# A change to a kernel

A Trainium2 kernel in raw Bass. Each change is traced through the code before it is run; then its result is given, and at the end why.

## The inputs

From the reference program:

~~~python
kernel_name = 'mk_lm_tower_d2_tok_ids2048_r4_48239a'
~~~

The reference program's inputs, by name, type and shape:

~~~text
x: int32 [8, 256]
L0_tok_Wq: float32 [4, 512, 128]
L0_tok_Wk: float32 [4, 512, 128]
L0_attn_Wr: float32 [2048, 512]
L0_attn_Wk: float32 [2048, 512]
L0_attn_Wv: float32 [2048, 512]
L0_attn_Wo: float32 [512, 2048]
L0_attn_time_decay: float32 [16, 128]
L0_attn_time_first: float32 [16, 128]
L0_attn_time_mix_k: float32 [1, 1, 512]
L0_attn_time_mix_v: float32 [1, 1, 512]
L0_attn_time_mix_r: float32 [1, 1, 512]
L0_ffn_w1: float32 [2048, 512]
L0_ffn_b1: float32 [2048]
L0_ffn_w2: float32 [512, 2048]
L0_ffn_b2: float32 [512]
L1_attn_Wq: float32 [512, 2048]
L1_attn_Wk: float32 [512, 2048]
L1_attn_Wv: float32 [512, 2048]
L1_attn_Wo: float32 [2048, 512]
L1_ffn_lut: float32 [16]
L1_ffn_gate_idx: int32 [1376, 512]
L1_ffn_up_idx: int32 [1376, 512]
L1_ffn_down_idx: int32 [512, 1376]
~~~

## The kernel

This version passes the check below. Parts that the changes do not touch are left out, as marked.

~~~python
from contextlib import ExitStack
import concourse.bass as bass
from concourse import mybir
ALU = mybir.AluOpType
ACT = mybir.ActivationFunctionType
AX = mybir.AxisListType
F32 = mybir.dt.float32
F16 = mybir.dt.float16
BF16 = mybir.dt.bfloat16
I32 = mybir.dt.int32
I16 = mybir.dt.int16
P = 128
B, S, D = 8, 256, 512
KT = D // P
NTOK = B * S
NT = NTOK // P
CH = 512
NC = NTOK // CH
TPC = CH // P
LAYERS = 4
# ... lines 21 to 23 left out
PW = 2048
EPS = 1e-5
SCALE = float(P) ** -0.5
RG = 2
# ... lines 28 to 45 left out
C_MR, C_MK, C_MV, C_DECAY, C_FIRST, C_B1, C_LUT = 0, 4, 8, 12, 28, 44, 60
N_PAR = 76
K_ID, K_MASK, K_IOTA, K_ROW, K_PET, K_PE = 0, 128, 256, 260, 772, 1796
N_CONST = K_PE + 2 * D
PASSES = ((0, 0), (0, 1), (1, 0))
def build(nc, a):
    with ExitStack() as ctx:
        def sb(name, shape, dt):
            return ctx.enter_context(nc.sbuf_tensor(name, shape, dt))
        def sem(name):
            return ctx.enter_context(nc.semaphore(name))
        h = sb("h", [P, NT, D], F32)
        planes = sb("planes", [P, 6, KT * NTOK], F16)
        wa = sb("wa", [P, 16384], F16)
        stg = sb("stg", [P, 2, PW], F32)
        ident = sb("ident", [P, P], F32)
        identb = sb("identb", [P, P], BF16)
        maskb = sb("maskb", [P, P], BF16)
        par = sb("par", [P, N_PAR], F32)
        mixc = sb("mixc", [P, 12], F32)
# ... lines 66 to 68 left out
        lutx = sb("lutx", [P, 8], I32)
        stat = sb("stat", [P, TPC, 6], F32)
        mv = sb("mv", [P, NT, 2], F32)
        rstd = sb("rstd", [P, NT], F32)
        half = sb("half", [P, TPC], F32)
        wsum = sb("wsum", [P, 8], F32)
        wsc = sb("wsc", [P, 8], F32)
# ... lines 76 to 79 left out
        ps = ctx.enter_context(nc.psum_tensor("ps", [P, 8, 512], F32))
        dec_dram = a["glu_dec"]
        def w32(at, n):
            return work[:, at:at + n]
        def w16(at, n):
            return work[:, at:at + n // 2].bitcast(F16)
# ... lines 86 to 106 stand in the diff
        to_ps, to_hi, to_free = sem("to_ps"), sem("to_hi"), sem("to_free")
        tow_done = sem("tow_done")
        ln_stat, ln_rstd, ln_x_ready, ln_T, ln_hi, ln_done = (sem(x) for x in ("ln_stat", "ln_rstd", "ln_x_ready", "ln_T", "ln_hi", "ln_done"))
        mix_tmp, mix_y, mix_hi, mix_lo = sem("mix_tmp"), sem("mix_y"), sem("mix_hi"), sem("mix_lo")
        r_ps, k2_ps, v_ps = sem("r_ps"), sem("k2_ps"), sem("v_ps")
        r_sb, k_sb, kv_sb, scan_done, s_sb, o32_sb, o_hi, o_lo = (sem(x) for x in ("r_sb", "k_sb", "kv_sb", "scan_done", "s_sb", "o32_sb", "o_hi", "o_lo"))
        wo_ps, wo_acc = sem("wo_ps"), sem("wo_acc")
        idx_in, dec_out = sem("idx_in"), sem("dec_out")
        par_cur = sem("par_cur")
        h_ps, g32, g_hi, g_lo = sem("h_ps"), sem("g32"), sem("g_hi"), sem("g_lo")
        mv_ps, mv_hi, mv_lo, mo_ps, mo_hi, mo_lo, mw_ps, mw_acc = (sem(x) for x in ("mv_ps", "mv_hi", "mv_lo", "mo_ps", "mo_hi", "mo_lo", "mw_ps", "mw_acc"))
        ga_ps, up_ps, silu_sb, prod_sb, gl_hi, gl_lo = (sem(x) for x in ("ga_ps", "up_ps", "silu_sb", "prod_sb", "gl_hi", "gl_lo"))
        out_sem = sem("out_sem")
        tick = sem("tick")
        te, ve, se, ge = nc.tensor, nc.vector, nc.scalar, nc.gpsimd
        def wait_apart(eng, which, value):
            eng.wait_ge(which, value)
            eng.sem_inc(tick, 1)
# ... lines 125 to 131 left out
        def halves(slot, piece, n=PW):
            at = piece * 2 * PW
            return [slot[:, at:at + n], slot[:, at + PW:at + PW + n]]
        def pe_project(u, bank, done, w, x):
            for kt in range(KT):
                for n, (i, j) in enumerate(PASSES):
                    mm = te.matmul(ps[:, bank, :], w(i, kt), x(j, kt), start=(kt == 0 and n == 0),
                                   stop=(kt == KT - 1 and n == 2))
            mm.then_inc(done, 1)
        def pe_scores(pe, u):
            pe.wait_ge(q_split, u + 1)
            pe.wait_ge(k_split, u + 1)
            for b in range(2):
# ... lines 145 to 152 left out
                mm = te.matmul(second[:, P:S], identb[:, :], maskb[:, :], start=False, stop=True)
            mm.then_inc(scored, 1)
        def pe_transpose_probs(pe, u):
            pe.wait_ge(probs, u + 1)
            for b in range(2):
                for i in range(3):
                    at = b * 384 + i * P
                    mm = te.transpose(ps[:, 4 + b, i * P:i * P + P], prob[:, at:at + P], ident[:, :])
            mm.then_inc(pT_ps, 1)
        def act_q(act, u):
            act.wait_ge(q_ps, u + 1)
            se.activation(qs[0], ps[:, 0, :], ACT.Copy, scale=SCALE).then_inc(q_hi, 1)
        def act_k(act, u):
            act.wait_ge(k_ps, u + 1)
            se.activation(ks[0], ps[:, 1, :], ACT.Copy).then_inc(k_hi, 1)
        def dve_q(dve, u):
            dve.wait_ge(q_hi, u + 1)
            ve.scalar_tensor_tensor(qs[1], ps[:, 0, :], SCALE, qs[0], ALU.mult, ALU.subtract).then_inc(q_split, 1)
        def dve_k(dve, u):
            dve.wait_ge(k_hi, u + 1)
            ve.tensor_tensor(ks[1], ps[:, 1, :], ks[0], ALU.subtract).then_inc(k_split, 1)
        def dve_max(dve, u):
            dve.wait_ge(scored, u + 1)
            ve.tensor_reduce(nmax[:, 0:2], ps[:, 2, 0:S].rearrange("p (b k) -> p b k", b=2), AX.X, ALU.max, negate=True)
            ve.tensor_reduce(nmax[:, 2:4], ps[:, 3, :].rearrange("p (b k) -> p b k", b=2), AX.X, ALU.max, negate=True).then_inc(row_max, 1)
        def act_exp(act, u):
            act.wait_ge(row_max, u + 1)
            for b in range(2):
                se.activation(prob[:, b * 384:b * 384 + P], ps[:, 2, b * P:b * P + P], ACT.Exp,
                              bias=nmax[:, b:b + 1], accum_out=rsum[:, b:b + 1])
                last = se.activation(prob[:, b * 384 + P:b * 384 + 384], ps[:, 3, b * S:b * S + S], ACT.Exp,
                                     bias=nmax[:, 2 + b:3 + b], accum_out=rsum[:, 2 + b:3 + b])
            last.then_inc(exps, 1)
        def dve_norm(dve, u):
# ... lines 187 to 189 left out
            for b in range(2):
                x = prob[:, b * 384:b * 384 + P]
                ve.tensor_scalar(x, x, rinv[:, b:b + 1], None, ALU.mult)
                x = prob[:, b * 384 + P:b * 384 + 384]
                last = ve.tensor_scalar(x, x, rinv[:, 2 + b:3 + b], None, ALU.mult)
            last.then_inc(probs, 1)
        pT_view = ps[:, 4:6, 0:384]
        def act_pT(act, u):
            act.wait_ge(pT_ps, u + 1)
            se.activation(pT[0].rearrange("p (b k) -> p b k", b=2), pT_view, ACT.Copy).then_inc(pT_hi, 1)
        def dve_pT(dve, u):
            dve.wait_ge(pT_hi, u + 1)
# ... lines 202 to 207 stand in the diff
                if isinstance(l, int):
                    return wa[:, at + l * 1024:at + l * 1024 + P]
                return wa[:, bass.ds(l * 1024 + at, P)]
            pe_project(u, bank, done, w, lambda j, kt: tokT[j][:, kt, c * CH:c * CH + CH])
# ... lines 212 to 217 stand in the diff
                pe.wait_ge(to_free, (96 + 4 * c + n + 1) if last_layer else u * 8 + n + 1)
                if kind == "T":
# ... lines 220 to 229 stand in the diff
                    k0 = c * TPC + 2 * b
# ... lines 231 to 248 stand in the diff
            chain(ins)
            for j in range(TPC):
                ins = ve.bn_aggr(mv[:, c * TPC + j, :], stat[:, j, :])
            chain(ins)
            ve.tensor_scalar(rstd[:, c * TPC:c * TPC + TPC], mv[:, c * TPC:c * TPC + TPC, 1], EPS, None, ALU.add).then_inc(ln_stat, 1)
        def ln_pool_chunk(pool, f, c):
            pool.wait_ge(ln_stat, 4 * f + c + 1)
            r = rstd[:, c * TPC:c * TPC + TPC]
            ge.tensor_tensor(r, r, half[:, :], ALU.pow).then_inc(ln_rstd, 1)
        def ln_dve_x(dve, f, c, j):
            e = 16 * f + 4 * c + j
            tt = c * TPC + j
            if j == 0:
# ... lines 262 to 268 stand in the diff
            pe.wait_ge(ln_x_ready, e + 1)
# ... lines 270 to 276 stand in the diff
            tt = c * TPC + j
            act.wait_ge(ln_T, e + 1)
            src = ln_bank(e).rearrange("p (k t) -> p k t", k=KT)
            se.activation(tokT[0][:, :, tt * P:tt * P + P], src, ACT.Copy).then_inc(ln_hi, 1)
        def ln_dve_lo(dve, f, c, j):
            e = 16 * f + 4 * c + j
            tt = c * TPC + j
            dve.wait_ge(ln_hi, e + 1 - 16)
            src = ln_bank(e).rearrange("p (k t) -> p k t", k=KT)
            ve.tensor_tensor(tokT[1][:, :, tt * P:tt * P + P], src, tokT[0][:, :, tt * P:tt * P + P],
                             ALU.subtract).then_inc(ln_done, 1)
        def ln_chunk(eng, part, f, c):
            for j in range(TPC):
                part(eng, f, c, j)
        def last_pair(eng, p, pairs):
            return eng.If(p > pairs - 2)
        def first_pair(eng, p):
            return eng.If(p < 1)
        O_RW, O_FF, O_GL = 0, 4 * NC * R_GROUPS, 4 * NC * (R_GROUPS + F_GROUPS)
        def out_tile(pe, n, bank, pairs):
            pe.wait_ge(wo_acc, n + 1)
            for m, (x, y) in enumerate(pairs):
                mm = te.matmul(ps[:, bank, :], x, y, start=(m == 0), stop=(m == len(pairs) - 1))
            mm.then_inc(wo_ps, 1)
        def accumulate(dve, n, bank, tt):
            dve.wait_ge(wo_ps, n + 5)
            ve.tensor_tensor(h[:, tt, :], ps[:, bank, :], h[:, tt, :], ALU.add).then_inc(wo_acc, 1)
# ... lines 304 to 310 stand in the diff
        o_buf = w32(2052, 512)
        oT = [[[w16(2564 + ((par_ * 2 + m) * 2 + i) * 256, 512) for i in range(2)] for m in range(RG)] for par_ in range(2)]
        D0 = 2564 + 8 * 256
        dec_idx = w32(D0, DEC).bitcast(I32)
        dec_v = w32(D0 + DEC, 8 * DEC).rearrange("p (j n) -> p j n", j=8)
        dec_m = [work[:, D0 + 9 * DEC + i * DEC // 2:D0 + 9 * DEC + (i + 1) * DEC // 2].bitcast(I16) for i in range(3)]
        assert D0 + 10.5 * DEC <= WORK
        def rw_w(slot, what, i, kt, m):
            at = (what % 2) * 1024 + kt * RG * P + m * P
            return halves(slot, what // 2)[i][:, at:at + P]
        def rw_wo(slot, i, m):
            at = 1024 + m * D
            return halves(slot, 1)[i][:, at:at + D]
        WR_RW = LAYERS
# ... lines 325 to 343 left out
        def rw_pe_proj(pe, p, s):
            g, c = s // 4, s % 4
            slot = weight_slot("rwkv", g)
            if c == 0:
                pe.wait_ge(w_ready, p * 4 + WR_RW + 2 * g + 2)
            for m in range(RG):
# ... lines 350 to 354 left out
                for what, done in ((0, r_ps), (1, k2_ps), (2, v_ps)):
                    for kt in range(KT):
                        for z, (i, j) in enumerate(PASSES):
                            mm = te.matmul(ps[:, 3 * m + what, :], rw_w(slot, what, i, kt, m),
                                           mix[what][j][:, kt, c * CH:c * CH + CH], start=(kt == 0 and z == 0),
                                           stop=(kt == KT - 1 and z == 2))
                    mm.then_inc(done, 1)
# ... lines 362 to 383 left out
        def rw_dve(dve, p, s, m):
# ... lines 385 to 397 left out
            for b in range(2):
                ins = ve.tensor_tensor_scan(s_buf[:, b, 1:257], w, kv_buf[:, b, 1:257], 0.0, ALU.mult, ALU.add)
# ... lines 400 to 409 left out
        def dec_block(dve, p, i):
# ... lines 411 to 419 left out
            lut = par[:, C_LUT:C_LUT + 16].bitcast(I32)
# ... lines 421 to 434 left out
            for b, n in ((0, 4), (1, 2), (2, 1)):
                pairs = dec_v[:, 0:8:8 // (2 * n), :].rearrange("p (n two) c -> p n two c", two=2)
                mask = dec_m[b].rearrange("p (n c) -> p n c", n=1).to_broadcast([P, n, DEC])
                ins = ve.copy_predicated(pairs[:, :, 0, :], mask, pairs[:, :, 1, :])
# ... lines 439 to 452 left out
        def split(pool, k, before, dst, nth, n=PW):
# ... lines 454 to 460 left out
        def ff_pe_proj(pe, p, s):
# ... lines 462 to 465 left out
            for m in range(4):
# ... lines 467 to 469 left out
                for kt in range(KT):
                    at = kt * CH + m * P
                    for x in range(2):
                        mm = te.matmul(ps[:, m, :], slot[:, at:at + P], tokT[x][:, kt, c * CH:c * CH + CH],
# ... lines 474 to 519 left out
        MU = LAYERS * NC
        vT = [[planes[:, 4, (q * 2 + i) * 2048:(q * 2 + i) * 2048 + 2048].rearrange("p (t d) -> p t d", t=TPC) for i in range(2)] for q in range(2)]
        oH = [[[planes[:, 5, ((q * 4 + j) * 2 + i) * 512:((q * 4 + j) * 2 + i) * 512 + 512] for i in range(2)] for j in range(4)] for q in range(2)]
        VB, OB, FB = 7, 6, 7
# ... lines 524 to 532 left out
        def mo_v(pe, p, s, j):
# ... lines 534 to 540 left out
            tt = c * TPC + j
            for kt in range(KT):
                for z, (x, y) in enumerate(PASSES):
                    mm = te.matmul(ps[:, VB, :], tokT[x][:, kt, tt * P:tt * P + P], halves(slot, 2)[y][:, kt * CH:kt * CH + CH],
# ... lines 545 to 548 left out
        def mo_out(pe, p, s, tt, prev_slot):
# ... lines 550 to 553 left out
            for z, (x, y) in enumerate(pairs):
                mm = te.matmul(ps[:, FB, :], x, y, start=(z == 0), stop=(z == len(pairs) - 1))
            mm.then_inc(mw_ps, 1)
        def mo_pv(pe, p, s, j):
            u = mo_u(p, s, j)
            pe.wait_ge(pT_split, u + 1)
            for b in range(2):
# ... lines 561 to 563 left out
                for z, (x, y) in enumerate(PASSES):
                    mm = te.matmul(ps[:, OB, b * S + P:b * S + S], vT[s % 2][x][:, 2 * b + 1, j * P:j * P + P],
# ... lines 566 to 622 left out
        def mo_dve(dve, p, s, j, nround, nstep, rcond, scond):
# ... lines 624 to 639 left out
            ve.tensor_tensor(oH[s % 2][j][1], ps[:, OB, :], oH[s % 2][j][0], ALU.subtract).then_inc(mo_lo, 1)
# ... lines 641 to 647 left out
        def gl_pe_proj(pe, t):
            g, c = GL_T[t]
            slot = weight_slot("glu", g)
            if c == 0:
                pe.wait_ge(w_ready, WR_GL + 3 * g + 3)
            for m in range(G_TILES[g]):
# ... lines 654 to 656 left out
                W = G_TILES[g] * P
                for piece, done in ((0, ga_ps), (1, up_ps)):
                    bank = 2 * (n % 2) + piece
                    for kt in range(KT):
                        for z, (i, j) in enumerate(PASSES):
                            at = kt * W + m * P
                            mm = te.matmul(ps[:, bank, :], halves(slot, piece)[i][:, at:at + P],
                                           tokT[j][:, kt, c * CH:c * CH + CH], start=(kt == 0 and z == 0),
                                           stop=(kt == KT - 1 and z == 2))
                    mm.then_inc(done, 1)
# ... lines 667 to 676 left out
        def gl_act(act, t):
            g, c = GL_T[t]
            for m in range(G_TILES[g]):
# ... lines 680 to 683 left out
                se.activation(sg_buf[n % 2], ps[:, 2 * (n % 2), :], ACT.Silu).then_inc(silu_sb, 1)
# ... lines 685 to 687 left out
                se.activation(hT[t % 2][m][0], sg_buf[n % 2], ACT.Copy).then_inc(gl_hi, 1)
        def gl_dve(dve, t):
            g, c = GL_T[t]
            for m in range(G_TILES[g]):
                n = gl_base(t) + m
                dve.wait_ge(silu_sb, n + 1)
                dve.wait_ge(up_ps, n + 1)
# ... lines 695 to 705 stand in the diff
            src = ln_bank(e).rearrange("p (k t) -> p k t", k=KT)
            se.activation(xT32[:, :, b, at:at + P], src, ACT.Copy).then_inc(ln_done, 1)
        def mix_ops(c):
            return [(12 * c + 3 * kt + w, kt, w) for kt in range(KT) for w in range(3)]
        def mix_pool(pool, c):
            for e, kt, w in mix_ops(c):
                if e % 12 == 0:
                    pool.wait_ge(ln_done, 4 * c + 4)
                if e >= 2:
                    pool.wait_ge(mix_y, e - 1)
                col = (0, 4, 8)[w] + kt
                ge.tensor_scalar(mix_t[e % 2].rearrange("p (b t) -> p b t", b=2), xT32[:, kt, :, 0:256],
                                 mixc[:, col:col + 1], 0.0, ALU.mult, ALU.add).then_inc(mix_tmp, 1)
# ... lines 719 to 748 stand in the diff
            tok_out_mm(pe, u, c, isinstance(l, int) and l == LAYERS - 1)
        def tok_act(act, l, c, nxt):
            u = l * 4 + c
            last = isinstance(l, int) and l == LAYERS - 1
# ... lines 753 to 758 stand in the diff
                se.activation(tok_dst(c, n, 0), ps[:, 6 + n % 2, :], ACT.Copy).then_inc(to_hi, 1)
            if not last:
                out(0), out(1)
            if nxt is not None:
                act_exp(act, u + 1)
# ... lines 764 to 776 stand in the diff
                dve_q(dve, u + 1)
                dve_k(dve, u + 1)
# ... lines 779 to 784 stand in the diff
                    dve.wait_ge(to_ps, 96 + 4 * c + n + 1)
                    ve.tensor_copy(h[:, c * TPC + i, :], ps[:, 6 + n % 2, :]).then_inc(to_free, 1)
                else:
                    dve.wait_ge(to_hi, u * 8 + n + 1)
                    ve.tensor_tensor(tok_dst(c, n, 1), ps[:, 6 + n % 2, :], tok_dst(c, n, 0), ALU.subtract).then_inc(to_free, 1)
            n_out = 4 if last else 8
            for n in range(n_out // 2):
                out(n)
            if nxt is not None:
# ... lines 794 to 803 stand in the diff
            with eng.Fori(0, pairs) as p:
                for s in range(8):
                    if s < 7:
                        nxt(eng, p, s + 1)
                    else:
                        with eng.If(p < pairs - 1):
                            nxt(eng, p + 1, 0)
                    own(eng, p, s)
        row = setup32[:, 0:D]
        peT = setup32[:, D:D + KT * S].rearrange("p (k t) -> p k t", k=KT)
        pe_rows = setup32[:, D + KT * S:D + KT * S + 2 * D].rearrange("p (a d) -> p a d", a=2)
# ... lines 815 to 836 stand in the diff
            for i in range(2 * F_GROUPS):
                if i < 2:
                    sp.wait_ge(w_ready, LAYERS - 1 + i)
                else:
                    sp.wait_ge(abs_done, i - 1)
                sp.dma_start(stg[:, i % 2, :], a["ff_w"][i]).then_inc(stg_full[i % 2], 16)
            for i in range(4):
                if i < 2:
                    sp.wait_ge(abs_done, 2 * F_GROUPS - 1 + i)
                else:
                    sp.wait_ge(w_ready, WR_RW + i - 1)
                sp.dma_start(stg[:, i % 2, :], a["rw_w"][i]).then_inc(stg_full[i % 2], 16)
            sp.wait_ge(mix_lo, 12 * NC)
            sp.dma_start(dec_idx, a["glu_idx"][:, 0:DEC]).then_inc(idx_in, 16)
            with sp.Fori(0, RW_PAIRS) as p:
                def rw_piece(k):
                    wait_apart(sp, w_ready, p * 4 + WR_RW + 4 + k - 1)
                    with last_pair(sp, p, RW_PAIRS):
                        sp.dma_start(stg[:, k % 2, :], a["ff_w"][k]).then_inc(stg_full[k % 2], 16)
                    with sp.If(p < RW_PAIRS - 1):
                        sp.dma_start(stg[:, k % 2, :], a["rw_w"][bass.ds(at_most(p * 4 + 4 + k, 2 * R_GROUPS - 1), 1)].rearrange("a p n -> (a p) n")).then_inc(stg_full[k % 2], 16)
# ... lines 858 to 873 left out
            sp.dma_start(b2row, a["b2"]).then_inc(b2_in, 16)
            with sp.Fori(2, F_GROUPS) as q:
                for k in range(2):
                    wait_apart(sp, w_ready, q * 2 + WR_FF + k - 1)
                    sp.dma_start(stg[:, k, :], a["ff_w"][bass.ds(q * 2 + k, 1)].rearrange("a p n -> (a p) n")).then_inc(stg_full[k], 16)
            with sp.Fori(0, 2 * M_GROUPS) as q:
                for k in range(2):
                    wait_apart(sp, w_ready, q * 2 + WR_MO + k - 1)
                    sp.dma_start(stg[:, k, :], a["mo_w"][bass.ds(q * 2 + k, 1)].rearrange("a p n -> (a p) n")).then_inc(stg_full[k], 16)
            sp.wait_ge(dec_out, 16 * DEC_BLOCKS + 16)
            at = 0
            for i in range(9):
                n = (G_WIDTH if i % 3 < 2 else D_WIDTH)[i // 3]
                sp.wait_ge(w_ready, WR_GL + i - 1)
                sp.dma_start(stg[:, i % 2, 0:n], dec_dram[:, at:at + n]).then_inc(stg_full[i % 2], 16)
                at += n
            for c in range(NC):
                sp.wait_ge(wo_acc, 2 + O_GL + 4 * (2 * NC + c) + 4)
                sp.dma_start(a["out"][:, c * TPC:c * TPC + TPC, :], h[:, c * TPC:c * TPC + TPC, :]).then_inc(out_sem, 16)
# ... lines 893 to 913 stand in the diff
                ternary(pool, k, P_FF // 2 + g, k, dst, 2 * g + k)
            with pool.Fori(0, RW_PAIRS) as p:
                for s in range(8):
                    rw_pool(pool, p, s)
                    if s >= 5:
                        with last_pair(pool, p, RW_PAIRS):
                            ln_pool_chunk(pool, 1, s - 5)
                    if s in (1, 2):
                        with pool.If(p > 0):
                            pool.wait_ge(wo_ps, p * 32 + 4)
                            rw_split(1, p, s - 1)
                    if s in (5, 6):
                        with pool.If(p < RW_PAIRS - 1):
                            pool.wait_ge(wo_ps, p * 32 + 20)
                            rw_split(0, p + 1, s - 5)
# ... lines 929 to 951 left out
            gl_w(0)
            for c in range(NC):
                ln_pool_chunk(pool, 3, c)
            gl_w(1)
            pool.wait_ge(wo_ps, O_GL + 20)
# ... lines 957 to 979 stand in the diff
                    if s < 7:
                        rw_act(act, p, s + 1)
                    else:
                        with act.If(p < RW_PAIRS - 1):
                            rw_act(act, p + 1, 0)
            ln_chunk(act, ln_act, 1, 0)
            ff_act(act, 0, 0)
            ln_chunk(act, ln_act, 1, 1)
            with act.Fori(0, FF_PAIRS) as p:
                for s in range(8):
                    if s < 7:
                        ff_act(act, p, s + 1)
                        if s < 2:
                            with first_pair(act, p):
                                ln_chunk(act, ln_act, 1, s + 2)
# ... lines 995 to 1008 left out
            for t in range(len(GL_T)):
                gl_act(act, t)
                if t < NC - 1:
                    ln_chunk(act, ln_act, 3, t + 1)
        @block.vector
        def _(dve):
            k = [0]
            def chain(ins):
                k[0] += 1
                ins.then_inc(dve_chain, 1)
                dve.wait_ge(dve_chain, k[0])
            ve.memset(ones, 1.0).then_inc(to_free, 2)
            ve.memset(wsum[:, :], 0.0).then_inc(wo_ps, 4)
            ve.memset(half[:, :], -0.5).then_inc(wo_acc, 2)
            ve.memset(rsum[:, :], 0.0).then_inc(dec_out, 16)
# ... lines 1024 to 1072 stand in the diff
            dve.wait_ge(act_chain, 2)
            for m in range(RG):
                rw_dve(dve, 0, 0, m)
            with dve.Fori(0, RW_PAIRS) as p:
                for s in range(8):
                    for m in range(RG):
# ... lines 1079 to 1105 left out
            with dve.Fori(0, FF_PAIRS) as p:
                for s in range(8):
# ... lines 1108 to 1118 left out
                    if s >= 4:
                        with first_pair(dve, p):
                            dve.wait_ge(b2_in, 16)
                            dve.wait_ge(wo_acc, 2 + O_FF + 4 * (s + 1))
                            for tt in range((s - 4) * TPC, (s - 3) * TPC):
                                ins = ve.tensor_tensor(h[:, tt, :], h[:, tt, :], b2row, ALU.add)
                            ins.then_inc(b2_added, 1)
                            dve.wait_ge(b2_added, s - 3)
# ... lines 1127 to 1147 left out
            ln_chunk(dve, ln_dve_lo, 3, 0)
            dve.wait_ge(mw_acc, 8 + 64)
            ln_dve_chunk(dve, 3, 3, chain)
            ln_chunk(dve, ln_dve_x, 3, 1)
            for t in range(len(GL_T)):
                gl_dve(dve, t)
                if t < NC - 1:
                    ln_chunk(dve, ln_dve_lo, 3, t + 1)
                if t < NC - 2:
                    ln_chunk(dve, ln_dve_x, 3, t + 2)
                if t > 0:
                    for j in range(TPC):
                        accumulate(dve, O_GL + 4 * (t - 1) + j, 6 + j % 2, GL_T[t - 1][1] * TPC + j)
            for j in range(TPC):
# ... lines 1162 to 1182 stand in the diff
            ff_pe_proj(pe, 0, 0)
            ln_chunk(pe, ln_pe, 1, 1)
            def ff_pe_next(pe, p, s):
                if 1 <= s < NC:
                    with first_pair(pe, p):
                        pe.wait_ge(ln_done, 16 + 4 * (s + 1))
                ff_pe_proj(pe, p, s)
                if 1 <= s < NC - 1:
                    with first_pair(pe, p):
                        ln_chunk(pe, ln_pe, 1, s + 1)
            steps8(pe, FF_PAIRS, ff_pe_out, ff_pe_next)
            ln_chunk(pe, ln_pe, 2, 0)
            pe.wait_ge(ln_done, 36)
# ... lines 1196 to 1202 left out
            pe.wait_ge(ln_done, 48)
# ... lines 1204 to 1208 left out
            pe.wait_ge(ln_done, 52)
            gl_pe_proj(pe, 0)
            ln_chunk(pe, ln_pe, 3, 1)
            for t in range(len(GL_T)):
                if t < len(GL_T) - 1:
                    if t + 1 < NC:
                        pe.wait_ge(ln_done, 48 + 4 * (t + 2))
# ... lines 1216 to 1219 left out
def kernel(**inputs):
# ... lines 1221 to 1224 left out
    W = {k: np.asarray(v) for k, v in inputs.items()}
# ... lines 1226 to 1233 left out
    tok_w = np.stack([flat(rows(W["L0_tok_Wq"][i], P), rows(W["L0_tok_Wk"][i], P)) for i in range(LAYERS)])
# ... lines 1235 to 1249 left out
    parts, at = [], 0
# ... lines 1251 to 1256 left out
    par = flat(cols(W["L0_attn_time_mix_r"]), cols(W["L0_attn_time_mix_k"]), cols(W["L0_attn_time_mix_v"]),
# ... lines 1258 to 1262 left out
    enc = np.zeros((S, D), f)
# ... lines 1264 to 1266 left out
    consts = np.concatenate([
        np.eye(P, dtype=f), np.where(i[None, :] > i[:, None], f(-1e30), f(0)),
        (i[:, None] + P * np.arange(KT)[None, :]).astype(f),
        np.broadcast_to(np.arange(D, dtype=f), (P, D)), flat(rows(enc.T, S)), flat(rows(enc, D))], axis=1)
# ... lines 1271 to 1283 left out
~~~

## The check

Each version is built for the chip and then run in the instruction-level simulator with its race detector on. The run must end, and the outputs must be finite and agree with the reference within bounds. A version can fail by a data race, a semaphore race, a deadlock, NaN or inf, wrong values, a read of memory that it has not written, or a refusal by the build. The simulator fills memory that was never written with NaN and refuses most reads of bytes that still belong to an earlier tile.

## Change 1, to the kernel above

~~~diff
--- before.py
+++ after.py
@@ -86,21 +86,23 @@
         def act_T(plane):
             return planes[:, plane, :].rearrange("p (k t) -> p k t", k=KT)
         tokT = [act_T(0), act_T(1)]
-        encR = [planes[:, 2 + i, :].rearrange("p (t d) -> p t d", t=NT) for i in range(2)]
+        def encR(half_, tt):
+            at = (tt % TPC) * NTOK + (tt // TPC) * CH
+            return planes[:, 2 + half_, at:at + D]
         setup32 = planes[:, 4:6, :].rearrange("p a b -> p (a b)").bitcast(F32)
         qs = [w16(i * 256, CH) for i in range(2)]
         ks = [w16(512 + i * 256, CH) for i in range(2)]
         prob = w32(1024, 768)
         pT = [w16(1792 + i * 384, 768) for i in range(2)]
         b2row = w32(5382, 512)
-        tok_tmp = [w32(2560 + i * 512, 512) for i in range(2)]
-        consts_in, b2_in, b2_added = sem("consts_in"), sem("b2_in"), sem("b2_added")
+        tok_tmp = [w32(2560 + i * 512, 512) for i in range(4)]
+        consts_in, rest_in, b2_in, b2_added = sem("consts_in"), sem("rest_in"), sem("b2_in"), sem("b2_added")
         stg_full = [sem(f"stg_full{i}") for i in range(2)]
         setup_done, abs_done, wsum_ps, scale_done = sem("setup_done"), sem("abs_done"), sem("wsum_ps"), sem("scale_done")
         w_ready = sem("w_ready")
         dve_chain, act_chain, pool_chain = sem("dve_chain"), sem("act_chain"), sem("pool_chain")
         dec_chain = sem("dec_chain")
-        enc32, enc_hi, enc_lo = sem("enc32"), sem("enc_hi"), sem("enc_lo")
+        enc32, enc_hi, enc_lo, enc_lo_rows = sem("enc32"), sem("enc_hi"), sem("enc_lo"), sem("enc_lo_rows")
         q_ps, k_ps, q_hi, k_hi, q_split, k_split = (sem(x) for x in ("q_ps", "k_ps", "q_hi", "k_hi", "q_split", "k_split"))
         scored, row_max, exps, inv_sum, probs = (sem(x) for x in ("scored", "row_max", "exps", "inv_sum", "probs"))
         pT_ps, pT_hi, pT_split = sem("pT_ps"), sem("pT_hi"), sem("pT_split")
@@ -202,6 +204,10 @@
             ve.tensor_tensor(pT[1].rearrange("p (b k) -> p b k", b=2), pT_view,
                              pT[0].rearrange("p (b k) -> p b k", b=2), ALU.subtract).then_inc(pT_split, 1)
         def tok_project(pe, l, u, c, q, bank, done):
+            if q == 0:
+                pe.wait_ge(enc_lo, 4 * (c + 1))
+                if c == 0:
+                    pe.wait_ge(w_ready, l + 1)
             base = 8192
             def w(i, kt):
                 at = base + i * 4096 + q * 512 + kt * P
@@ -212,6 +218,7 @@
         TOK_OUT = [("T", i) for i in range(KT)] + [("R", i) for i in (1, 0, 3, 2)]
         def tok_out_mm(pe, u, c, last_layer):
             pe.wait_ge(pT_split, u + 1)
+            pe.wait_ge(enc_lo_rows, 4 * (c + 1))
             outs = TOK_OUT[4:] if last_layer else TOK_OUT
             for n, (kind, i) in enumerate(outs):
                 bank = 6 + n % 2
@@ -220,10 +227,10 @@
                     for b in range(2):
                         k0 = c * TPC + 2 * b
                         for m, (x, y) in enumerate(PASSES):
-                            te.matmul(ps[:, bank, b * S:b * S + S], encR[x][:, k0, i * P:i * P + P],
+                            te.matmul(ps[:, bank, b * S:b * S + S], encR(x, k0)[:, i * P:i * P + P],
                                       pT[y][:, b * 384:b * 384 + S], start=(m == 0), stop=False)
                         for m, (x, y) in enumerate(PASSES):
-                            mm = te.matmul(ps[:, bank, b * S + P:b * S + S], encR[x][:, k0 + 1, i * P:i * P + P],
+                            mm = te.matmul(ps[:, bank, b * S + P:b * S + S], encR(x, k0 + 1)[:, i * P:i * P + P],
                                            pT[y][:, b * 384 + S:b * 384 + 384], start=False, stop=(m == 2))
                 else:
                     b, late = i // 2, i % 2
@@ -231,18 +238,21 @@
                     terms = [(k0, P if late else 0)] + ([(k0 + 1, S)] if late else [])
                     for z, (kk, at) in enumerate(terms):
                         for m, (x, y) in enumerate(PASSES):
-                            mm = te.matmul(ps[:, bank, :], pT[y][:, b * 384 + at:b * 384 + at + P], encR[x][:, kk, :],
+                            mm = te.matmul(ps[:, bank, :], pT[y][:, b * 384 + at:b * 384 + at + P], encR(x, kk),
                                            start=(z == 0 and m == 0), stop=(z == len(terms) - 1 and m == 2))
                 mm.then_inc(to_ps, 1)
         def tok_dst(c, n, half_):
             kind, i = TOK_OUT[n]
             if kind == "T":
                 return tokT[half_][:, i, c * CH:c * CH + CH]
-            return encR[half_][:, c * TPC + i, :]
+            return encR(half_, c * TPC + i)
         def ln_x(e):
-            return w32((1536 if e < 16 else 5382) + e % 4 * 512, 512)
+            if e < 16:
+                x = planes[:, 4 + e % 4 // 2, :].bitcast(F32).rearrange("p (k t) -> p k t", k=KT)
+                return x[:, 2 * (e % 2):2 * (e % 2) + 2, (NTOK - CH) // 2:NTOK // 2]
+            return w32(5382 + e % 4 * 512, 512).rearrange("p (k t) -> p k t", k=2)
         def ln_bank(e):
-            return ps[:, 4 + e % 2, :]
+            return ps[:, (6 if e < 16 else 4) + e % 2, :]
         def ln_dve_chunk(dve, f, c, chain):
             for j in range(TPC):
                 ins = ve.bn_stats(stat[:, j, :], h[:, c * TPC + j, :])
@@ -262,7 +272,7 @@
                 dve.wait_ge(ln_rstd, 4 * f + c + 1)
             if e >= 4:
                 dve.wait_ge(ln_T, e - 3)
-            ve.tensor_scalar(ln_x(e), h[:, tt, :], mv[:, tt, 0:1], rstd[:, tt:tt + 1], ALU.subtract,
+            ve.tensor_scalar(ln_x(e), h[:, tt, :].rearrange("p (k t) -> p k t", k=2), mv[:, tt, 0:1], rstd[:, tt:tt + 1], ALU.subtract,
                              ALU.mult).then_inc(ln_x_ready, 1)
         def ln_pe(pe, f, c, j):
             e = 16 * f + 4 * c + j
@@ -270,7 +280,7 @@
             if e >= 2:
                 pe.wait_ge(ln_done, e - 1)
             for kt in range(KT):
-                mm = te.transpose(ln_bank(e)[:, kt * P:kt * P + P], ln_x(e)[:, kt * P:kt * P + P], ident[:, :])
+                mm = te.transpose(ln_bank(e)[:, kt * P:kt * P + P], ln_x(e)[:, kt // 2, kt % 2 * P:kt % 2 * P + P], ident[:, :])
             mm.then_inc(ln_T, 1)
         def ln_act(act, f, c, j):
             e = 16 * f + 4 * c + j
@@ -304,7 +314,7 @@
         mix = [[act_T(2 * i), act_T(2 * i + 1)] for i in range(3)]
         xT32 = w32(3584, 4 * 514).rearrange("p (k b t) -> p k b t", k=KT, b=2)
         mix_t = [w32(5640 + i * 512, 512) for i in range(2)]
-        mix_out = [w32(i * 512, 512) for i in range(2)]
+        mix_out = [w32(at, 512) for at in (2560, 3072, 6664)]
         r_buf, k_buf = w32(0, 512), w32(512, 512)
         kv_buf = w32(1024, 514).rearrange("p (b t) -> p b t", b=2)
         s_buf = w32(1538, 514).rearrange("p (b t) -> p b t", b=2)
@@ -695,11 +705,11 @@
                 ve.tensor_tensor(sg_buf[n % 2], sg_buf[n % 2], ps[:, 2 * (n % 2) + 1, :], ALU.mult).then_inc(prod_sb, 1)
                 dve.wait_ge(gl_hi, n + 1)
                 ve.tensor_tensor(hT[t % 2][m][1], sg_buf[n % 2], hT[t % 2][m][0], ALU.subtract).then_inc(gl_lo, 1)
-        def mix_act_copy(act, c, j):
-            e = 4 * c + j
+        def mix_act_copy(act, f, c, j):
+            e = 16 * f + 4 * c + j
             act.wait_ge(ln_T, e + 1)
             if c == 0 and j == 0:
-                act.wait_ge(setup_done, 2)
+                act.wait_ge(setup_done, 1)
             if c > 0 and j == 0:
                 act.wait_ge(mix_y, 12 * c)
             b, at = j // 2, 1 + (j % 2) * P
@@ -719,30 +729,35 @@
         def mix_dve(dve, c):
             for e, kt, w in mix_ops(c):
                 dve.wait_ge(mix_tmp, e + 1)
-                if e >= 2:
-                    dve.wait_ge(mix_lo, e - 1)
+                if e >= 3:
+                    dve.wait_ge(mix_lo, e - 2)
                 col = (C_MR, C_MK, C_MV)[w] + kt
-                ve.scalar_tensor_tensor(mix_out[e % 2].rearrange("p (b t) -> p b t", b=2), xT32[:, kt, :, 1:257],
+                ve.scalar_tensor_tensor(mix_out[e % 3].rearrange("p (b t) -> p b t", b=2), xT32[:, kt, :, 1:257],
                                         par[:, col:col + 1], mix_t[e % 2].rearrange("p (b t) -> p b t", b=2),
                                         ALU.mult, ALU.add).then_inc(mix_y, 1)
-                if e % 12 > 0:
-                    mix_dve_lo(dve, e - 1)
+                if e % 12 > 1:
+                    mix_dve_lo(dve, e - 2)
+            mix_dve_lo(dve, 12 * c + 10)
+            mix_dve_lo(dve, 12 * c + 11)
         def mix_dst(e, i):
             c, r = e // 12, e % 12
             return mix[r % 3][i][:, r // 3, c * CH:c * CH + CH]
         def mix_dve_lo(dve, e):
             dve.wait_ge(mix_hi, e + 1)
-            ve.tensor_tensor(mix_dst(e, 1), mix_out[e % 2], mix_dst(e, 0), ALU.subtract).then_inc(mix_lo, 1)
+            ve.tensor_tensor(mix_dst(e, 1), mix_out[e % 3], mix_dst(e, 0), ALU.subtract).then_inc(mix_lo, 1)
         def mix_act(act, c):
             for e, kt, w in mix_ops(c):
                 act.wait_ge(mix_y, e + 1)
-                se.activation(mix_dst(e, 0), mix_out[e % 2], ACT.Copy).then_inc(mix_hi, 1)
+                se.activation(mix_dst(e, 0), mix_out[e % 3], ACT.Copy).then_inc(mix_hi, 1)
         TOK_HALF = 4
         def tok_pe(pe, l, c, nxt):
             u = l * 4 + c
             if nxt is not None:
                 tok_project(pe, nxt[0], u + 1, nxt[1], 0, 0, q_ps)
                 tok_project(pe, nxt[0], u + 1, nxt[1], 1, 1, k_ps)
+            if isinstance(l, int) and c > 0:
+                ln_chunk(pe, ln_pe, 0, c - 1)
+                pe.wait_ge(ln_done, 4 * c)
             pe_transpose_probs(pe, u)
             if nxt is not None:
                 pe_scores(pe, u + 1)
@@ -753,6 +768,8 @@
             if nxt is not None:
                 act_q(act, u + 1)
                 act_k(act, u + 1)
+            if last and c > 0:
+                ln_chunk(act, mix_act_copy, 0, c - 1)
             act_pT(act, u)
             def out(n):
                 act.wait_ge(to_ps, u * 8 + n + 1)
@@ -764,13 +781,15 @@
             if not last:
                 for n in range(2, 8):
                     out(n)
-            if c % 2:
-                k = c // 2
+            if last and c > 0:
+                mix_act(act, c - 1)
+            if c < 2:
+                k = c
                 act.wait_ge(stg_full[k], l * 16 + 16 * (P_ABS // 2 + 1))
                 se.activation(stg[:, k, :], stg[:, k, :], ACT.Abs, accum_out=wabs(l, k)).then_inc(abs_done, 1)
         def wabs(l, k):
             return wsum[:, k * 4 + l:k * 4 + l + 1] if isinstance(l, int) else wsum[:, bass.ds(l + k * 4, 1)]
-        def tok_dve(dve, l, c, nxt):
+        def tok_dve(dve, l, c, nxt, chain):
             u = l * 4 + c
             last = isinstance(l, int) and l == LAYERS - 1
             if nxt is not None:
@@ -779,6 +798,8 @@
             dve_pT(dve, u)
             if nxt is not None:
                 dve_max(dve, u + 1)
+            if last and c > 0:
+                mix_dve(dve, c - 1)
             def out(n):
                 if last:
                     i = TOK_OUT[4 + n][1]
@@ -794,10 +815,19 @@
                 dve_norm(dve, u + 1)
             for n in range(n_out // 2, n_out):
                 out(n)
-        def tower(eng, body):
+            if last:
+                dve.wait_ge(to_free, 2 + 96 + 4 * (c + 1))
+                ln_dve_chunk(dve, 0, c, chain)
+                ln_chunk(dve, ln_dve_x, 0, c)
+        def tower(eng, body, encode=None, before_last=None):
             with eng.Fori(0, LAYERS - 1) as l:
                 for c in range(NC):
                     body(eng, l, c, (l, c + 1) if c < NC - 1 else (l + 1, 0))
+                    if c == 0 and encode is not None:
+                        with first_pair(eng, l):
+                            encode(NC - 1)
+            if before_last is not None:
+                before_last()
             for c in range(NC):
                 body(eng, LAYERS - 1, c, (LAYERS - 1, c + 1) if c < NC - 1 else None)
         def steps8(eng, pairs, own, nxt):
@@ -815,22 +845,25 @@
         tok_cols = setup32[:, 2560:2560 + NTOK].bitcast(I32)
         tok_rows_i = setup32[:, 4608:4624].bitcast(I32)
         tok_rows = setup32[:, 4624:4640]
-        ones = setup32[:, 4640:4768]
+        ones = w32(7200, P)
         mask32 = work[:, 6000:6132]
         iota = work[:, 6128:6132]
         def enc_dst(e, half_):
             c, n = e // 8, e % 8
-            return tokT[half_][:, n, c * CH:c * CH + CH] if n < 4 else encR[half_][:, c * TPC + n - 4, :]
+            return tokT[half_][:, n, c * CH:c * CH + CH] if n < 4 else encR(half_, c * TPC + n - 4)
         block = ctx.enter_context(nc.Block())
         @block.sync
         def _(sp):
             sp.dma_start(mask32, a["consts"][:, P:P + 132]).then_inc(consts_in, 16)
-            sp.dma_start(setup32[:, 0:2560], a["consts"][:, K_ROW:K_ROW + 2560]).then_inc(consts_in, 16)
-            sp.dma_start(tok_cols, a["tok_cols"]).then_inc(consts_in, 16)
-            sp.dma_start(tok_rows_i, a["tok_rows"]).then_inc(consts_in, 16)
-            sp.dma_start(ident[:, :], a["consts"][:, 0:P]).then_inc(consts_in, 16)
-            sp.dma_start(par[:, :], a["par"]).then_inc(consts_in, 16)
-            for i in range(LAYERS):
+            sp.dma_start(setup32[:, 0:1536], a["consts"][:, K_ROW:K_ROW + 1536]).then_inc(consts_in, 16)
+            sp.dma_start(tok_cols[:, 0:CH], a["tok_cols"][:, 0:CH]).then_inc(consts_in, 16)
+            sp.dma_start(stg[:, 0, 0:1024], a["tok_w"][0]).then_inc(stg_full[0], 16)
+            sp.dma_start(setup32[:, 1536:2560], a["consts"][:, K_ROW + 1536:K_ROW + 2560]).then_inc(rest_in, 16)
+            sp.dma_start(tok_rows_i, a["tok_rows"]).then_inc(rest_in, 16)
+            sp.dma_start(ident[:, :], a["consts"][:, 0:P]).then_inc(rest_in, 16)
+            sp.dma_start(par[:, :], a["par"]).then_inc(rest_in, 16)
+            sp.dma_start(tok_cols[:, CH:NTOK], a["tok_cols"][:, CH:NTOK]).then_inc(rest_in, 16)
+            for i in range(1, LAYERS):
                 if i >= 2:
                     sp.wait_ge(w_ready, i - 1)
                 sp.dma_start(stg[:, i % 2, 0:1024], a["tok_w"][i]).then_inc(stg_full[i % 2], 16)
@@ -893,21 +926,27 @@
             sp.wait_ge(out_sem, 16 * NC)
         @block.gpsimd
         def _(pool):
-            for i in range(LAYERS):
+            def tok_split(i):
                 split(pool, i % 2, i // 2, [wa[:, 8192 + x * 4096 + i * 1024:8192 + x * 4096 + i * 1024 + 1024] for x in range(2)], i, 1024)
+            def enc_low_rows(c):
+                for n in range(TPC):
+                    e = 8 * c + 4 + n
+                    pool.wait_ge(enc_hi, e + 1)
+                    ge.tensor_tensor(enc_dst(e, 1), tok_tmp[e % 4], enc_dst(e, 0), ALU.subtract).then_inc(enc_lo_rows, 1)
+            tok_split(0), enc_low_rows(0), enc_low_rows(1), tok_split(1), tok_split(2)
+            enc_low_rows(2), enc_low_rows(3), tok_split(3)
             def rw_split(g, pp, k):
                 slot = weight_slot("rwkv", g)
                 idx = pp * 4 + 2 * (g % 2) + k if not isinstance(pp, int) else 4 * pp + 2 * (g % 2) + k
                 before = P_RW // 2 + pp * 2 + (g % 2) if isinstance(pp, int) else pp * 2 + (P_RW // 2 + g % 2)
                 split(pool, k, before, halves(slot, k), WR_RW + idx if isinstance(pp, int) else idx + WR_RW)
-            rw_split(0, 0, 0), rw_split(0, 0, 1)
-            pool.wait_ge(q_ps, MU)
+            for c in range(NC):
+                ln_pool_chunk(pool, 0, c)
+                mix_pool(pool, c)
+                if c == 0:
+                    rw_split(0, 0, 0), rw_split(0, 0, 1)
             pool.wait_ge(k_ps, MU)
             rw_split(1, 0, 0), rw_split(1, 0, 1)
-            for c in range(NC):
-                ln_pool_chunk(pool, 0, c)
-            for c in range(NC):
-                mix_pool(pool, c)
             def ffn_piece(g, k):
                 pool.wait_ge(scale_done, 1)
                 dst = weight_slot("ffn", g)[:, k * PW:k * PW + PW]
@@ -957,23 +996,21 @@
             gl_w(2)
         @block.scalar
         def _(act):
-            def enc(e):
-                act.wait_ge(enc32, e + 1)
-                se.activation(enc_dst(e, 0), tok_tmp[e % 2], ACT.Copy).then_inc(enc_hi, 1)
-            for e in range(32):
-                enc(e)
+            def encode(c):
+                for e in range(8 * c, 8 * c + 8):
+                    act.wait_ge(enc32, e + 1)
+                    se.activation(enc_dst(e, 0), tok_tmp[e % 4], ACT.Copy).then_inc(enc_hi, 1)
+            encode(0), encode(1)
             act_q(act, 0)
             act_k(act, 0)
+            encode(2)
             act_exp(act, 0)
-            tower(act, tok_act)
-            act.wait_ge(setup_done, 1)
+            tower(act, tok_act, encode)
+            ln_chunk(act, mix_act_copy, 0, NC - 1)
+            mix_act(act, NC - 1)
             se.activation(wtmp[:, :], par[:, C_DECAY:C_DECAY + HEADS], ACT.Exp).then_inc(act_chain, 1)
             act.wait_ge(act_chain, 1)
             se.activation(wdec[:, :], wtmp[:, :], ACT.Exp, scale=-1.0).then_inc(act_chain, 1)
-            for c in range(NC):
-                for j in range(TPC):
-                    mix_act_copy(act, c, j)
-                mix_act(act, c)
             rw_act(act, 0, 0)
             with act.Fori(0, RW_PAIRS) as p:
                 for s in range(8):
@@ -1024,49 +1061,49 @@
             ve.memset(stat[:, :, :], 0.0).then_inc(dec_chain, 1)
             ve.memset(mv[:, :, :], 0.0).then_inc(mw_ps, 8)
             ve.memset(rstd[:, :], 0.0).then_inc(mw_acc, 8)
-            dve.wait_ge(consts_in, 96)
-            lut = par[:, C_LUT:C_LUT + 16].bitcast(I32).rearrange("p (j b) -> p j b", b=2)
-            ve.tensor_tensor(lutx[:, :], lut[:, :, 0], lut[:, :, 1], ALU.bitwise_xor)
-            ve.tensor_copy(identb[:, :], ident[:, :])
-            ve.tensor_copy(maskb[:, :], mask32[:, 0:P])
-            ve.tensor_scalar(mixc[:, :], par[:, 0:12], -1.0, 1.0, ALU.mult, ALU.add).then_inc(setup_done, 1)
-            chain(ve.tensor_copy(tok_rows, tok_rows_i))
+            def setup():
+                dve.wait_ge(rest_in, 80)
+                lut = par[:, C_LUT:C_LUT + 16].bitcast(I32).rearrange("p (j b) -> p j b", b=2)
+                ve.tensor_tensor(lutx[:, :], lut[:, :, 0], lut[:, :, 1], ALU.bitwise_xor)
+                ve.tensor_copy(identb[:, :], ident[:, :])
+                ve.tensor_copy(maskb[:, :], mask32[:, 0:P])
+                ve.tensor_scalar(mixc[:, :], par[:, 0:12], -1.0, 1.0, ALU.mult, ALU.add)
+                chain(ve.tensor_copy(tok_rows, tok_rows_i))
             def enc_low(e):
                 dve.wait_ge(enc_hi, e + 1)
-                ve.tensor_tensor(enc_dst(e, 1), tok_tmp[e % 2], enc_dst(e, 0), ALU.subtract).then_inc(enc_lo, 1)
-            for e in range(32):
-                c, n = e // 8, e % 8
-                if e >= 2:
-                    dve.wait_ge(enc_lo, e - 1)
-                if n < 4:
-                    for b in range(2):
-                        ins = ve.scalar_tensor_tensor(tok_tmp[e % 2][:, b * S:b * S + S], tok_cols[:, c * CH + b * S:c * CH + b * S + S],
-                                                      iota[:, n:n + 1], peT[:, n, :], ALU.is_equal, ALU.add)
-                else:
-                    tt = c * TPC + n - 4
-                    ins = ve.scalar_tensor_tensor(tok_tmp[e % 2], row, tok_rows[:, tt:tt + 1], pe_rows[:, tt % 2, :],
-                                                  ALU.is_equal, ALU.add)
-                ins.then_inc(enc32, 1)
-                if e > 0:
-                    enc_low(e - 1)
-            enc_low(31)
+                ve.tensor_tensor(enc_dst(e, 1), tok_tmp[e % 4], enc_dst(e, 0), ALU.subtract).then_inc(enc_lo, 1)
+            def encode(c):
+                for e in range(8 * c, 8 * c + 8):
+                    n = e % 8
+                    if e == 4:
+                        setup()
+                    if e >= 4:
+                        dve.wait_ge(enc_lo if n >= 4 else enc_lo_rows, (e - 4) // 8 * 4 + (e - 4) % 4 + 1)
+                    if n < 4:
+                        for b in range(2):
+                            ins = ve.scalar_tensor_tensor(tok_tmp[e % 4][:, b * S:b * S + S], tok_cols[:, c * CH + b * S:c * CH + b * S + S],
+                                                          iota[:, n:n + 1], peT[:, n, :], ALU.is_equal, ALU.add)
+                    else:
+                        tt = c * TPC + n - 4
+                        ins = ve.scalar_tensor_tensor(tok_tmp[e % 4], row, tok_rows[:, tt:tt + 1], pe_rows[:, tt % 2, :],
+                                                      ALU.is_equal, ALU.add)
+                    ins.then_inc(enc32, 1)
+                    if 0 < n < 5:
+                        enc_low(e - 1)
+            dve.wait_ge(consts_in, 48)
+            encode(0), encode(1)
             dve_q(dve, 0)
             dve_k(dve, 0)
+            encode(2)
             dve_max(dve, 0)
             dve_norm(dve, 0)
-            tower(dve, tok_dve)
+            tower(dve, lambda *x: tok_dve(*x, chain), encode,
+                  lambda: ve.memset(xT32[:, :, :, 0:1], 0.0).then_inc(setup_done, 1))
             dve.wait_ge(wsum_ps, 1)
-            chain(ve.tensor_reduce(wsc[:, 0:2], ps[:, 6, 0:8].rearrange("p (w g) -> p w g", w=2), AX.X, ALU.add))
+            chain(ve.tensor_reduce(wsc[:, 0:2], ps[:, 3, 0:8].rearrange("p (w g) -> p w g", w=2), AX.X, ALU.add))
             chain(ve.tensor_scalar(wsc[:, 2:4], wsc[:, 0:2], 1.0 / (FF * D), 1e-8, ALU.mult, ALU.max))
             ve.reciprocal(wsc[:, 4:6], wsc[:, 2:4]).then_inc(scale_done, 1)
-            ve.memset(xT32[:, :, :, 0:1], 0.0).then_inc(setup_done, 1)
-            for c in range(NC):
-                ln_dve_chunk(dve, 0, c, chain)
-            for c in range(NC):
-                for j in range(TPC):
-                    ln_dve_x(dve, 0, c, j)
-                mix_dve(dve, c)
-                mix_dve_lo(dve, 12 * c + 11)
+            mix_dve(dve, NC - 1)
             for b in range(2):
                 for x in (kv_buf, s_buf):
                     ins = ve.memset(x[:, b, 0:1], 0.0)
@@ -1162,21 +1199,17 @@
                 accumulate(dve, O_GL + 44 + j, 6 + j % 2, 12 + j)
         @block.tensor
         def _(pe):
-            pe.wait_ge(enc_lo, 32)
-            pe.wait_ge(w_ready, LAYERS)
             tok_project(pe, 0, 0, 0, 0, 0, q_ps)
             tok_project(pe, 0, 0, 0, 1, 1, k_ps)
             pe_scores(pe, 0)
             tower(pe, tok_pe)
             pe.wait_ge(abs_done, 2 * F_GROUPS)
-            pe.wait_ge(to_free, 2 + 96 + 16)
-            te.matmul(ps[:, 6, 0:8], ones, wsum[:, :], start=True, stop=True).then_inc(wsum_ps, 1)
-            for c in range(NC):
-                for j in range(TPC):
-                    ln_pe(pe, 0, c, j)
-            pe.wait_ge(mix_lo, 48)
-            pe.wait_ge(ln_done, 16)
+            te.matmul(ps[:, 3, 0:8], ones, wsum[:, :], start=True, stop=True).then_inc(wsum_ps, 1)
+            ln_chunk(pe, ln_pe, 0, NC - 1)
+            pe.wait_ge(scale_done, 1)
+            pe.wait_ge(mix_lo, 12)
             rw_pe_proj(pe, 0, 0)
+            pe.wait_ge(mix_lo, 12 * NC)
             steps8(pe, RW_PAIRS, rw_pe_out, rw_pe_proj)
             ln_chunk(pe, ln_pe, 1, 0)
             pe.wait_ge(ln_done, 20)
~~~

### Trace

1. The diff, in order.
 - encR becomes a function with new column offsets in planes 2 and 3. tok_tmp gets 4 buffers. rest_in and enc_lo_rows are new.
 - tok_project waits on enc_lo and w_ready; tok_out_mm waits on enc_lo_rows.
 - ln_x for e < 16 moves to planes 4 and 5, and its ln_bank to banks 6 and 7.
 - mix_out gets 3 buffers, at 2560, 3072 and 6664. mix_dve lags its low halves by two.
 - LN 0 and the mix of chunks 0 to 2 run inside the last tower layer. abs moves to c = 0 and 1.
 - `ones` moves to work 7200. Encode, input DMAs and the Pool order are split up. The wsum matmul goes to bank 3. PE starts rwkv at mix_lo 12.

2. encR addresses. at = (tt%4)*2048 + (tt//4)*512. For tt=0: 0; tt=6: 4096+512; tt=15: 6144+1536=7680, ending at 8192, the plane's size. Chunk c therefore owns columns c*512 of each 2048 block, exactly `mix_dst` for chunk c. tok_out_mm of chunk c reads k0 = 4c+2b and k0+1 only. Does mixing chunk 0 destroy live rows? It runs at l=3, c=1, after DVE has met to_ps for u=12, and the tokT chunk 0 projection is older still. Nothing live is lost.

3. tok_tmp reuse. e=4 waits enc_lo 1 (low of e=0, by DVE). e=7 waits enc_lo 4, and enc_low(3) was issued at e=4. e=8 waits enc_lo_rows 1 (low of e=4, by Pool). e=24 waits enc_lo_rows 8+0+1=9, which is e=20. Each low follows enc_hi, so ACT has read too. `0 < n < 5` gives 4 DVE lows per chunk, matching `enc_lo, 4 * (c + 1)`; Pool gives 4 per chunk.

4. Input data. consts_in 48 covers three DMAs: mask with iota, setup32 0:1536 (row and peT), and the first 512 tok_cols. Those are all that e=0..3 reads. rest_in 80 covers five DMAs, met in setup() before e=4 reads rows. Who now orders par for ACT's decay exp? ACT meets setup_done 1, which DVE raises after rest_in 80. mixc loses its own increment, but Pool meets ln_stat from later DVE work, and the chain wait stands after mixc's write.

5. Start-up deadlock? Pool: tok_split(0), rows 0 and 1, tok_split(1), (2), rows 2 and 3, tok_split(3). ACT at l=0, c=0 needs ff_w[0], sent at w_ready 3, before Pool needs chunk 3. ACT then runs encode(3), raising enc_hi to 32, which frees rows 3 and tok_split(3), so w_ready 4 releases ff_w[1] for c=1. PE needs enc_lo 12 at c=1 and 16 at c=2; both encodes precede them on DVE. PE's w_ready for the next layer at c=3 is l+2, at most 4. No cycle.

6. abs counts. The wait is l*16+48; slot 0 has two tok_w and then ff_w[0]. The order 2l+k is unchanged, and the eighth abs comes at l=3, c=1. Pool's rw_split(0,0,1) needs abs_done 8. ACT reaches it after mix_act(0), which needs mix_pool(0), already issued before the split. Closed.

7. Last layer, c=0. DVE copies out and waits to_free 2+96+4=102, then statistics, Pool pow, and ln_x e=0..3 with no ln_T wait. c=1: PE projects u=14, then transposes e=0,1 and waits ln_done 1 for e=2. ACT does act_q, act_k, then the copies; setup_done was raised before the last layer. PE waits ln_done 4 and goes on. DVE does q, k, pT, max(14), then mix_dve(0). ACT gets row_max(14) before that block, then runs mix_act(0). DVE's out comes later, and PE waits only on to_free meanwhile. At c=3, ln_pool_chunk(0,3) follows mix_pool(2), whose mix_y comes from mix_dve(2), earlier in the same DVE pass. Progress at every trip.

8. PSUM. Can the LN transpose hit bank 6 or 7 while DVE still reads it? ln_x_ready follows the to_free wait, so no. Tower writes to 6 and 7 follow `pe.wait_ge(ln_done, 4 * c)`, so ACT has finished. The Trainium skill makes any two engines in one bank and quadrant a collision, so bank 3 matters: act_exp(15) precedes probs 16, which PE met before the wsum matmul. The DVE reduce of bank 3 precedes scale_done 1, which PE waits on before rwkv banks 0 to 5.

9. ln_x bytes. In a plane seen as fp32 [4,1024], e%2 picks blocks 0,1 or 2,3 and columns 768:1024, two runs of 256 = 512. Mix chunks 0 to 2 end at column 768 of each block, hence disjoint. Chunk 3's mix needs ln_done 16 through Pool, after all transposes. e≥4 waits ln_T e-3. PE reads [kt//2, (kt%2)*128], the same element order. The setup data beneath was last read by DVE itself in encode(3).

10. Work columns. tok_tmp 2560:4608, xT32 3584:5640, mix_t 5640:6664, mix_out[2] 6664:7176, ones 7200:7328. The passing ln_x for e≥16 already reaches 7430, so ones is inside. The xT32 memset meets Pool's reads of tok_tmp[2] and [3]: PE waited enc_lo_rows 16 at l=0, c=3, and DVE later met u=3's results. mix_t over iota comes after ln_done 4, long past encode. mix_out at 2560 starts where pT ends.

11. Mix triple buffer. e=2 does low 0; e=3 waits mix_lo 1; e=11 does low 9; then 10 and 11 follow. e=12 waits 10 with 12 present. mix_t[e%2] is rewritten after mix_y e-1. xT32 for chunk c waits mix_y 12c, after Pool and DVE have read chunk c-1.

12. Early rwkv start. mix_lo 12 means chunk 0's hi and lo are written, in DVE order; step 0 uses chunk 0 only. mix_lo 48 stands before the rest. Dropping Pool's q_ps wait is covered by k_ps 16: the Trainium skill says matmuls complete in program order, and the q group of u=15 precedes the k group. dec_idx over xT32 still waits mix_lo 48. oT over mix_out is written after rw_dve work, behind mix_dve(3) on DVE.

13. Legality: Pool's new subtract touches SBUF only, fp32 and fp16, and no PSUM. The hidden body of split and rwkv's own waits are not printed, and nothing printed changes their order. The riskiest new access is the LN transpose into banks 6 and 7 between tower outputs; the to_free wait before ln_x and the ln_done wait on PE close it. The forecast is a pass.

Verdict before the run: it passes the check (chance of passing: 83 in 100).

### Result

The version passed the check.

## Why change 1 passed

A near version deadlocked:

~~~text
DeadlockException: Deadlock detected!
simulate(): machine quiescent with 21 timeline(s) still parked — deadlock:
  core 0 I-1268: parked on SemWait { wait: SyncWait { sync_type: semaphore, id: 104, ant_name: Some("stg_full0"), wait_mode: sem_ge_reg, wait_value: None, wait_reg: Some("Activation_tmp_1264") }, receive_overhead_ns: 4 }
  core 0 I-3319: parked on SemWait { wait: SyncWait { sync_type: semaphore, id: 116, ant_name: Some("enc_hi"), wait_mode: sem_ge_imm, wait_value: Some(25), wait_reg: None }, receive_overhead_ns: 7 }
[cut]
~~~

From that version to this one:

~~~diff
--- before.py
+++ after.py
@@ -934,6 +934,6 @@
                     pool.wait_ge(enc_hi, e + 1)
                     ge.tensor_tensor(enc_dst(e, 1), tok_tmp[e % 4], enc_dst(e, 0), ALU.subtract).then_inc(enc_lo_rows, 1)
-            tok_split(0), enc_low_rows(0), enc_low_rows(1), tok_split(1)
-            enc_low_rows(2), enc_low_rows(3), tok_split(2), tok_split(3)
+            tok_split(0), enc_low_rows(0), enc_low_rows(1), tok_split(1), tok_split(2)
+            enc_low_rows(2), enc_low_rows(3), tok_split(3)
             def rw_split(g, pp, k):
                 slot = weight_slot("rwkv", g)
@@ -1100,9 +1100,9 @@
             tower(dve, lambda *x: tok_dve(*x, chain), encode,
                   lambda: ve.memset(xT32[:, :, :, 0:1], 0.0).then_inc(setup_done, 1))
-            mix_dve(dve, NC - 1)
             dve.wait_ge(wsum_ps, 1)
-            chain(ve.tensor_reduce(wsc[:, 0:2], ps[:, 6, 0:8].rearrange("p (w g) -> p w g", w=2), AX.X, ALU.add))
+            chain(ve.tensor_reduce(wsc[:, 0:2], ps[:, 3, 0:8].rearrange("p (w g) -> p w g", w=2), AX.X, ALU.add))
             chain(ve.tensor_scalar(wsc[:, 2:4], wsc[:, 0:2], 1.0 / (FF * D), 1e-8, ALU.mult, ALU.max))
             ve.reciprocal(wsc[:, 4:6], wsc[:, 2:4]).then_inc(scale_done, 1)
+            mix_dve(dve, NC - 1)
             for b in range(2):
                 for x in (kv_buf, s_buf):
@@ -1205,7 +1205,7 @@
             tower(pe, tok_pe)
             pe.wait_ge(abs_done, 2 * F_GROUPS)
-            pe.wait_ge(to_free, 2 + 96 + 16)
-            te.matmul(ps[:, 6, 0:8], ones, wsum[:, :], start=True, stop=True).then_inc(wsum_ps, 1)
+            te.matmul(ps[:, 3, 0:8], ones, wsum[:, :], start=True, stop=True).then_inc(wsum_ps, 1)
             ln_chunk(pe, ln_pe, 0, NC - 1)
+            pe.wait_ge(scale_done, 1)
             pe.wait_ge(mix_lo, 12)
             rw_pe_proj(pe, 0, 0)
~~~

The easiest place to break is the start-up loop between ACT, SP and Pool. In `tok_act` at c = 0, ACT waits on `stg_full[k]` for the `ff_w` piece before it reaches `encode(NC - 1)`. SP sends `ff_w[0]` only after `sp.wait_ge(w_ready, LAYERS - 1 + i)`, which is 3.

In the near version Pool ran `enc_low_rows(3)` before `tok_split(2)`. The first wait of `enc_low_rows(3)` is `enc_hi` 29, which only ACT's encode(3) can raise. With `w_ready` stuck at 2 the ring is closed: ACT, `stg_full0`, SP, `w_ready` 3, Pool, `enc_hi` 29, ACT. The message shows ACT's register wait on `stg_full0`. It also shows a wait on `enc_hi` 25, likely DVE's `enc_low(24)`; the Pool and SP waits fall in the cut part.

The passing line `tok_split(0), enc_low_rows(0), enc_low_rows(1), tok_split(1), tok_split(2)` needs nothing from encode(3). `w_ready` reaches 3, `ff_w[0]` lands, and ACT runs encode(3). Then Pool finishes the rows and `tok_split(3)`, giving `w_ready` 4 for `ff_w[1]`, which ACT needs at c = 1.

The deciding rule comes from the code: each engine takes its waits in program order, so no increment may stand behind a wait that depends on it. The message confirms the standstill.

The trace in hindsight. The forecast was right. Step 5 decided it: it placed `tok_split(2)` ahead of chunk 3's rows and followed `ff_w[0]` "sent at w_ready 3, before Pool needs chunk 3", the very order the near version lacked. Step 6's 48 uses `P_ABS`, whose value is not printed; step 12's `oT` ordering and step 13's remark on `split` also rest on left-out lines. The pass settles, for the simulator, the doubts about banks 6 and 7, bank 3, the work-column overlaps and the early rwkv start. It settles none of them for the chip.

To carry over. When encode work is moved behind a staging wait on one engine, follow that wait through the DMA issuer to the engine that frees the buffer. Check that this engine's queue holds no earlier wait on the moved work.
